# A change to a kernel

A Trainium2 kernel in raw Bass. Each change is traced through the code before it is run; then its result is given, and at the end why.

## The inputs

From the reference program:

~~~python
kernel_name = 'mk_gnn_preln_d4_gnn_r32_cd4fd2'
~~~

The reference program's inputs, by name, type and shape:

~~~text
x: float32 [3125, 64]
src: int32 [53125]
dst: int32 [53125]
edge_attr_64: float32 [53125, 64]
edge_weight: float32 [53125]
L1_gnn_W: float32 [64, 64]
L1_gnn_b: float32 [64]
L2_gnn_W_self: float32 [64, 64]
L2_gnn_W_neigh: float32 [64, 64]
L3_gnn_msg_W1: float32 [192, 128]
L3_gnn_msg_b1: float32 [128]
L3_gnn_msg_W2: float32 [128, 64]
L3_gnn_msg_b2: float32 [64]
L3_gnn_node_W1: float32 [128, 128]
L3_gnn_node_b1: float32 [128]
L3_gnn_node_W2: float32 [128, 64]
L3_gnn_node_b2: float32 [64]
L3_gnn_ln_scale: float32 [64]
L3_gnn_ln_offset: float32 [64]
~~~

## The kernel

This version passes the check below. Parts that the changes do not touch are left out, as marked.

~~~python
from contextlib import ExitStack
import concourse.bass as bass
from concourse import mybir
F32 = mybir.dt.float32
F16 = mybir.dt.float16
BF16 = mybir.dt.bfloat16
I32 = mybir.dt.int32
ALU = mybir.AluOpType
ACT = mybir.ActivationFunctionType
AX = mybir.AxisListType
N = 3125
E = 53125
D = 64
HID = 128
P = 128
# ... lines 16 to 18 left out
T = -(-E // P)
# ... lines 20 to 24 left out
ROUNDS = -(-NC // 4)
# ... lines 26 to 32 left out
PAIRS = T // 2
PW = 20
PC = NC * PW
PS = 8
# ... lines 37 to 39 left out
ITB = PAIRS // PS
# ... lines 41 to 45 left out
TK = T + KC
# ... lines 47 to 51 left out
HIGH = -(-N // SPAN)
# ... lines 53 to 65 left out
NB = (T - IT1 * Q * G) // (2 * PS)
T1 = IT1 * Q * G
SC = PS * PW
SS = 16
KEYS = 3224
SUMS1 = Q * IT1 + PS * NB
# ... lines 72 to 92 left out
assert len(SUM_AT) == Q * IT1 and max(SUM_AT) < NB * Q
# ... lines 94 to 107 left out
assert {c for b in EARLY_AT for c in EARLY_AT[b] if b <= NB - 4} == {*range(READY[0]), *range(SIDE, SIDE + READY[1])}
assert max(EARLY_AT) == NB - 3 and (NB - 1) % 2 == 1
assert PAIRS == PS * ITB and AW % 2 == 0 and AW >= WIDE and THR >= NC
# ... lines 111 to 113 left out
def general_path(nc, sem, base_row, x, src, dst, edge_attr, edge_weight, w1, b1, w2s, w2n, mw1, mb1, mw2, mb2,
                 nw1, nb1, nw2, nb2, ln_scale, ln_offset, out):
    with ExitStack() as ctx:
        def sb(name, shape, dt=F32):
            return ctx.enter_context(nc.sbuf_tensor(name, shape, dt))
        table = nc.dram_tensor("general_table", [N, D], F32, kind="Internal").ap()
        pr_table = nc.dram_tensor("general_pr_table", [N + W, HID], F32, kind="Internal").ap()
        drel_flat = nc.dram_tensor("general_drel_flat", [T * P], F32, kind="Internal").ap()
# ... lines 122 to 185 left out
        ld_edges, ld_x, ld_w = sem("ld_edges"), sem("ld_x"), sem("ld_w")
        fills = sem("fills")
# ... lines 188 to 211 left out
        ev = sem
        def on_sync(sp):
            sp.dma_start(xs[:, :, :], x.rearrange("(p c) d -> p c d", c=NC)).then_inc(ld_x, 16)
# ... lines 215 to 227 left out
            for a, b in loads:
                sp.dma_start(a, b).then_inc(ld_w, 16)
# ... lines 230 to 232 left out
            sp.wait_ge(fills, 7)
# ... lines 234 to 241 left out
            def l3_loads(it, q, base, edges):
                sp.wait_ge(seg_done[q], 1 + PASS_L3 * IT + it)
                if edges == G * P:
                    sp.dma_start(X[:, q, :, D:2 * D],
                                 edge_attr[bass.ds(base * P, G * P), :].rearrange("(j e) d -> e j d", e=P)).then_inc(edges_loaded[q], 16)
# ... lines 247 to 253 left out
                sp.dma_start(drel_bc[:, q, :], drel_flat[bass.ds(base * P, G * P)].partition_broadcast(P)).then_inc(drel_loaded[q], 16)
                _, nodes = nc.values_load_multi_w_load_instructions(
                    base_row[0:1, bass.ds(base, G)], engines=[sp.engine], min_val=0, max_val=N - 1,
                    skip_runtime_bounds_check_because="dst holds node numbers")
                for j in range(G):
                    sp.dma_start(prw[:, q, j, :], pr_table[bass.ds(nodes[j], W), :]).then_inc(prw_loaded[q], 16)
            with sp.Fori(0, IT - 1) as it:
# ... lines 261 to 267 left out
        def on_gpsimd(pool):
# ... lines 269 to 275 left out
            pool.affine_select(out=ident[:, :], in_=ident[:, :], compare_op=ALU.not_equal, fill=1.0,
                               base=0, pattern=[[-1, P]], channel_multiplier=1).then_inc(fills, 1)
            pool.tensor_copy(iota_row[:, :], iota_i[:, :]).then_inc(fills, 1)
            pool.tensor_copy(iota_p[:, :], iota_ip[:, :]).then_inc(fills, 1)
            pool.memset(ones_row[:, :], 1.0).then_inc(fills, 1)
            pool.memset(neg_half[:, :], -0.5).then_inc(fills, 1)
            pool.memset(ow[:, :, :, :], 1.0).then_inc(fills, 1)
            pool.memset(X[:, :, :, :], 0.0).then_inc(fills, 1)
# ... lines 284 to 286 left out
            def gathers(g):
                pool.wait_ge(table_stored, 16 * (g + 1))
                with pool.Fori(0, IT) as it:
                    for q in range(Q):
                        pool.wait_ge(idx_ready[q], g * IT + it + 1)
                        pool.wait_ge(seg_done[q], 1 + (g + 1) * IT + it)
                        pool.sem_inc(gathers_begun, 1)
# ... lines 294 to 297 left out
            pool.wait_ge(fills, 7)
# ... lines 299 to 316 left out
        def on_scalar(act):
            for free in x_t_ready + hid_ready + msg_ready:
                act.sem_inc(free, 1)
            def copy_idx(n, g, it, q):
                act.wait_ge(seg_done[q], 1 + n)
                nc.scalar.copy(idx[:, q, :], src_i[:, bass.ds(it * (Q * G) + q * G, G)]).then_inc(idx_ready[q], 1)
            act.wait_ge(ev("edge_cols"), 3)
            act.wait_ge(fills, 7)
            with act.Fori(0, IT) as it:
                for q in range(Q):
                    act.wait_ge(seg_done[q], 1 + it)
                    nc.scalar.copy(ow[:, q, :, 1], wcol[:, bass.ds(it * (Q * G) + q * G, G)]).then_inc(ev(f"ow_ready{q}"), 1)
            for g in range(5):
                with act.Fori(0, IT) as it:
# ... lines 331 to 342 left out
            act.sem_inc(ev("pr_ready"), 1)
            with act.Fori(0, IT) as it:
# ... lines 345 to 373 left out
        def on_tensor(pe):
            for free in seg_done + hid_done + msg_done:
                pe.sem_inc(free, 1)
            def edge_pass(n0, lhs, more=None):
                with pe.Fori(0, IT) as it:
# ... lines 379 to 406 left out
            pe.wait_ge(fills, 7)
# ... lines 408 to 413 left out
            pe.wait_ge(ld_w, 16 * 20)
# ... lines 415 to 429 left out
            turn_acc("sum_ps3")
            pe.wait_ge(ev("conv1_in"), 1)
# ... lines 432 to 462 left out
            with pe.Fori(0, IT) as it:
# ... lines 464 to 522 left out
        def on_vector(dve):
            dve.sem_inc(acc_step, Q * G)
# ... lines 525 to 551 left out
            def edge_pass(n, weighted=False, acc=acc_t, rows=D, l3=False):
                with dve.Fori(0, IT) as it:
                    for q in range(Q):
                        base = it * (Q * G) + q * G
                        dve.wait_ge(seg_done[q], 1 + n * IT + it)
                        for j in range(G):
                            t = base + j
                            if weighted:
                                op = dve.tensor_scalar(onehot[:, q, j, :], iota_row[:, :], drel[:, bass.ds(t, 1)], wcol[:, bass.ds(t, 1)],
                                                       ALU.is_equal, ALU.mult)
                            else:
                                op = dve.tensor_scalar(onehot[:, q, j, :], iota_row[:, :], drel[:, bass.ds(t, 1)], None, ALU.is_equal)
# ... lines 564 to 567 left out
                    for q in range(Q):
                        base = it * (Q * G) + q * G
                        bank = q % 2 if l3 else q
                        _, nodes = nc.values_load_multi_w_load_instructions(
                            base_row[0:1, bass.ds(base, G)], engines=[dve.engine], min_val=0, max_val=N - 1,
                            skip_runtime_bounds_check_because="dst holds node numbers")
                        dve.wait_ge(seg_done[q], 1 + n * IT + it + 1)
                        for j in range(G):
                            dve.wait_ge(acc_step, Q * G + n * T + base + j)
                            window = acc[:, bass.ds(nodes[j], W)]
# ... lines 578 to 590 left out
            dve.wait_ge(ld_x, 16)
            dve.wait_ge(fills, 7)
# ... lines 593 to 613 left out
            for g in range(3):
                clear_acc()
                dve.sem_inc(table_ready, 1)
# ... lines 617 to 628 left out
            dve.sem_inc(table_ready, 1)
            edge_pass(PASS_L1, weighted=True)
            dve.wait_ge(ev("sum_ps3"), 1)
            dve.wait_ge(table_stored, 16 * 4)
            dve.tensor_tensor(cur[:, :, :], cur[:, :, :], big_nodes, ALU.add).then_inc(ev("conv1_in"), 1)
# ... lines 634 to 645 left out
            dve.sem_inc(table_ready, 1)
            dve.sem_inc(ev("h_L2"), 1)
# ... lines 648 to 659 left out
            dve.sem_inc(table_ready, 1)
            dve.sem_inc(ev("h_L3"), 1)
            edge_pass(PASS_L3, l3=True)
            dve.wait_ge(ev("y1_used"), ROUNDS)
            link(dve.tensor_tensor(total[:, :, :], big_nodes, per_feature(nb2_bc), ALU.add))
            normalize(cur[:, :, :], total[:, :, :])
            link(dve.tensor_tensor(cur[:, :, :], cur[:, :, :], per_feature(scale_bc), ALU.mult))
            link(dve.tensor_tensor(cur[:, :, :], cur[:, :, :], per_feature(offset_bc), ALU.add))
            link(dve.tensor_tensor(hs[:, :, :], hs[:, :, :], cur[:, :, :], ALU.add))
            dve.tensor_tensor(xs[:, :, :], xs[:, :, :], hs[:, :, :], ALU.add).then_inc(ev("out_ready"), 1)
        return {'sync': on_sync, 'gpsimd': on_gpsimd, 'scalar': on_scalar, 'tensor': on_tensor, 'vector': on_vector}
def dense_path(nc, sem, base_row, pair_row, x, src, dst, edge_attr, edge_weight, w1, b1, w2s, w2n, mw1, mb1, mw2, mb2,
               nw1, nb1, nw2, nb2, ln_scale, ln_offset, out):
    with ExitStack() as ctx:
        def sb(name, shape, dt=F32):
            return ctx.enter_context(nc.sbuf_tensor(name, shape, dt))
        table = nc.dram_tensor("table", [NPAD, D], F32, kind="Internal").ap()
# ... lines 677 to 682 stand in the diff
        carved = {"prep": 0, "l3": 0}
        def carve(phase, n):
            at = carved[phase]
            carved[phase] = at + n
            assert at + n <= NC * AW // 2
            return a_words[:, at:at + n]
        raw_dst, raw_src, raw_w = (carve("prep", 4 * P) for _ in range(3))
        group_base, pair_base, next_base = (carve("prep", 4).bitcast(I32) for _ in range(3))
        assert carved["prep"] <= EARLY
        raw_dst, raw_src = raw_dst.bitcast(I32), raw_src.bitcast(I32)
        src_lo, src_hi = (carve("prep", 4 * P).bitcast(I32) for _ in range(2))
        drel_t, src_t, dst_t, key_r_t, key_l_t, key_b_t, key_rest = (carve("prep", 4 * P) for _ in range(7))
        src_low = carve("prep", 4 * P).bitcast(I32)
        drel_16, low_16 = (carve("prep", 2 * P).bitcast(F16) for _ in range(2))
# ... lines 697 to 707 left out
        iota_8 = sb("iota_8", [P, P, 8], F16)
        iota_r = sb("iota_r", [P, PC], F16)
        chunk_start = sb("chunk_start", [P, NC])
        ones = sb("ones", [P, 1])
        odd = sb("odd", [P, 1], I32)
# ... lines 713 to 732 left out
        small = pair[:, 3 * TK:NC * D].bitcast(F16)
        key_b = small[:, 0:PAIRS]
        xs_h = xs[:, 0:NC - 1, :].rearrange("p c d -> p (c d)").bitcast(F16)
# ... lines 736 to 755 left out
        acc_h = acc_mem[:, :].bitcast(F16)
        hot_l_at = 8 * PC
        keys_at = hot_l_at + 2 * 8 * P
        hot_l = [m.rearrange("p (v k) -> p v k", k=8) for m in
# ... lines 760 to 762 left out
        key_l = acc_h[:, 2 * (KEYS + TK):2 * (KEYS + TK) + T]
        assert keys_at // 2 + THR <= KEYS and N + GW <= NPAD <= KEYS and RP <= P
        half = NC * 2 * D
        x_parts = [m.bitcast(F16)[:, 0:half].rearrange("p (s k d) -> p s k d", k=2, d=D)
                   for m in (acc_mem[:, 0:half // 2], pair[:, 0:half // 2])]
        sums_t = acc_mem[:, half // 2:half // 2 + 2 * 4 * P].rearrange("p (r e) -> p r e", r=2)
        acc_t = acc_mem[0:D, :]
        h_t = acc_mem[D:2 * D, 0:NPAD]
        cur_h = cur[:, :, :].rearrange("p c d -> p (c d)").bitcast(F16)
# ... lines 772 to 786 left out
        drel_bc = carve("l3", Q * G * P // 2)[0:RP, :].bitcast(F16).rearrange("p (q e) -> p q e", q=Q)
# ... lines 788 to 794 left out
        h_parts = carve("l3", NC * D).bitcast(F16).rearrange("p (k c f) -> p k c f", k=2, f=D)
        keys = carve("l3", NM * P // 2).bitcast(F16).rearrange("p (u e) -> p u e", u=NM)
        hot_low = carve("l3", NM * 2 * P).bitcast(F16).rearrange("p (u m e) -> p u m e", u=NM, m=4)
        chunk_of = carve("l3", NM * (HIGH + 1)).rearrange("p (u s) -> p u s", u=NM)[:, :, 0:HIGH]
        picked = carve("l3", HIGH * D).rearrange("p (s f) -> p s f", f=D)
# ... lines 800 to 813 left out
        early_parts = [m.rearrange("p (s k d) -> p s k d", k=2, d=D) for m in
                       (iota_8[:, :, :].rearrange("p a k -> p (a k)"), acc_mem[:, KEYS:KEYS + 8 * D].bitcast(F16))]
        late_parts = cur_h[:, 0:len(LATE_CHUNKS) * 2 * D].rearrange("p (s k d) -> p s k d", k=2, d=D)
        turn2_at = len(LATE_CHUNKS) * D
        turn2_ring = cur[:, :, :].rearrange("p c d -> p (c d)")[:, turn2_at:turn2_at + 2 * 4 * P].rearrange("p (r e) -> p r e", r=2)
        assert turn2_at + 2 * 4 * P <= NC * D and KEYS + 8 * D <= (8 * PC + 2 * 8 * P + 4 * TK) // 2
        def part3(s):
            if s in LATE_CHUNKS:
                return late_parts[:, LATE_CHUNKS.index(s), :, :]
            return early_parts[s >= SIDE][:, s - SIDE * (s >= SIDE), :, :]
        def spare(n):
            return wcol[:, 0:n * D].rearrange("p (c d) -> p c d", d=D)
        spilled_words = a_words[:, SS * AW // 2:]
        spill = nc.dram_tensor("spilled_adjacency", [P, NC - SS, AW], F16, kind="Internal").ap()
        place = [0]
        def carve1(n):
            at = place[0]
            place[0] = at + n
# ... lines 832 to 842 stand in the diff
        seg = ctx.enter_context(nc.psum_tensor("seg", [P, 4, 512], F32))
        big_nodes = big[:, :, :].rearrange("p a b -> p (a b)")[:, 0:NC * D].rearrange("p (c d) -> p c d", d=D)
        banks = [big[:, b, :] for b in range(4)] + [seg[:, b, :] for b in range(4)]
        ld_edges, ld_x, ld_w, ld_l3 = sem("dense_ld_edges"), sem("dense_ld_x"), sem("dense_ld_w"), sem("ld_l3")
        fills = sem("dense_fills")
        pads = sem("dense_pads")
        drel_stored = sem("drel_stored")
        lanes_ready, hot_r_ready = sem("lanes_ready"), sem("hot_r_ready")
# ... lines 851 to 856 stand in the diff
        edges_loaded = [sem(f"edges_loaded{q}") for q in range(Q)]
        drel_loaded = [sem(f"drel_loaded{q}") for q in range(Q)]
        prw_loaded = [sem(f"prw_loaded{q}") for q in range(Q)]
        onehot_t_ready = [sem(f"onehot_t_ready{q}") for q in range(Q)]
        transposed = [sem(f"transposed{r}") for r in range(2)]
        x_t_ready = [sem(f"x_t_ready{r}") for r in range(2)]
        hid_done = [sem(f"hid_done{r}") for r in range(2)]
        hid_ready = [sem(f"hid_ready{r}") for r in range(2)]
        msg_done = [sem(f"msg_done{r}") for r in range(2)]
        msg_ready = [sem(f"msg_ready{r}") for r in range(2)]
        acc_step = sem("acc_step")
        dve_chain = sem("dve_chain")
        pool_chain = sem("pool_chain")
        table_ready, table_stored = sem("table_ready"), sem("table_stored")
        tail_loaded = sem("tail_loaded")
        ev = sem
# ... lines 873 to 889 left out
        def load_nodes(eng, row, at, n, top):
            _, v = nc.values_load_multi_w_load_instructions(
                row[0:1, bass.ds(at, n)], engines=[eng.engine], min_val=0, max_val=top,
# ... lines 893 to 899 left out
        def tile_widths(dve):
            dve.tensor_scalar(odd[:, :], iota_43[:, :], 1, None, ALU.bitwise_and).then_inc(ev("widths_ready"), 1)
            dve.wait_ge(ev("widths_ready"), 1)
            dve.tensor_scalar(shift[:, :], odd[:, :], float(SHIFT), None, ALU.mult).then_inc(ev("widths_ready"), 1)
            dve.tensor_scalar(width[:, :], odd[:, :], float(SECOND - FIRST), float(FIRST), ALU.mult, ALU.add).then_inc(ev("widths_ready"), 1)
        def load_edges(sp):
# ... lines 906 to 913 left out
            sp.dma_start(xs[:, 0:NC - 1, :], x[0:(NC - 1) * P, :].rearrange("(c p) d -> p c d", p=P)).then_inc(ld_x, 16)
            sp.wait_ge(ev("x_padded"), 1)
            sp.dma_start(xs[0:LASTN, NC - 1, :], x[(NC - 1) * P:N, :]).then_inc(ld_x, 16)
            for a, b in ((w1_sb[0:D, :], w1), (w1_sb[D:2 * D, :], w1), (w2_cat[:, 0:D], w2n), (w2_cat[:, D:2 * D], w2s),
                         (b1_bc[:, :], b1.partition_broadcast(P))):
                sp.dma_start(a, b).then_inc(ld_w, 16)
        def early_done(eng):
            eng.wait_ge(ld_edges, 13 * 16)
            eng.wait_ge(bases_loaded, 8 * 16)
            eng.wait_ge(ld_x, 32)
            eng.wait_ge(ld_w, 16 * 5)
            eng.wait_ge(fills, FILLS)
        def load_bases(act):
            act.wait_ge(pads, 4)
            for c in range(4):
                tiles = min(P, T - c * P)
                act.dma_start(pair_base[0:tiles, c:c + 1],
                              bass.AP(dst.tensor, c * P * P, [[2 * P, tiles // 2], [0, 2], [1, 1]]),
                              allow_slow_non_contiguous=True).then_inc(bases_loaded, 16)
                after = min(P, T - 1 - c * P)
                act.dma_start(next_base[0:after, c:c + 1],
                              bass.AP(dst.tensor, (c * P + 1) * P, [[P, after], [1, 1]]),
                              allow_slow_non_contiguous=True).then_inc(bases_loaded, 16)
            load_rows(act, raw_w, edge_weight)
            act.wait_ge(fills, FILLS - 1)
            nc.scalar.copy(st_d[:, 0:1], ones[:, :]).then_inc(fills, 1)
        def on_sync(sp):
            for many, rows, flat in ((1, drel_16, drel_flat), (2, low_16, low_flat)):
                sp.wait_ge(ev("rows_16_ready"), many)
# ... lines 943 to 956 stand in the diff
            sp.wait_ge(ev("parts_ready"), len(PIECES) + 2 * ROUNDS + 3)
            sp.wait_ge(table_ready, 3)
            sp.dma_start(table_nodes[:, HALVES[0], :], hs[:, HALVES[0], :]).then_inc(table_stored, 16)
            sp.wait_ge(ev("adjacency_over"), 1)
            sp.dma_start(mw1_r, mw1[D:2 * D, :]).then_inc(ev("mw1_r_loaded"), 16)
            for a, b in ((mw1_se[0:D, :], mw1[0:D, :]), (mw1_se[D:2 * D, :], mw1[2 * D:3 * D, :]),
                         (mb1_sb, mb1.rearrange("(p a) -> p a", a=1)), (mw2_sb, mw2),
                         (nw1_ah[0:D, :], nw1[D:2 * D, :]), (nw1_ah[D:2 * D, :], nw1[0:D, :]),
                         (nb1_sb, nb1.rearrange("(p a) -> p a", a=1)), (nw2_sb, nw2),
                         (nb2_bc, nb2.partition_broadcast(P)),
                         (scale_bc, ln_scale.partition_broadcast(P)), (offset_bc, ln_offset.partition_broadcast(P)),
                         *((mb2_sb[r * D:(r + 1) * D, :], mb2.rearrange("(p a) -> p a", a=1)) for r in range(2))):
                sp.dma_start(a, b).then_inc(ld_l3, 16)
            sp.wait_ge(table_ready, 4)
            sp.dma_start(table_nodes[:, HALVES[1], :], hs[:, HALVES[1], :]).then_inc(table_stored, 16)
            def load_keys(m, tile, u):
                sp.wait_ge(senders_ready, m + 1)
                sp.dma_start(keys[:, u, :], low_flat[bass.ds(tile * P, P)].partition_broadcast(P)).then_inc(keys_loaded[u], 16)
# ... lines 975 to 978 left out
            def edge_loads(it, q, base, edges):
                sp.wait_ge(hid_done[q % 2], 1 + 2 * it + q // 2)
                if edges == G * P:
                    sp.dma_start(X[:, q, :, D:2 * D],
                                 edge_attr[bass.ds(base * P, G * P), :].rearrange("(j e) d -> e j d", e=P)).then_inc(edges_loaded[q], 16)
# ... lines 984 to 990 left out
                sp.dma_start(drel_bc[:, q, :], drel_flat[bass.ds(base * P, G * P)].partition_broadcast(RP)).then_inc(drel_loaded[q], 16)
            def node_loads(q, base):
                node = load_nodes(sp, base_row, base, 1, N - 1)[0]
                sp.dma_start(prw[:, q, :], pr_table[bass.ds(node, GW), :].rearrange("r (k h) -> (r k) h", k=3)).then_inc(prw_loaded[q], 16)
            sp.wait_ge(drel_stored, 64)
            sp.wait_ge(ev("x_cleared"), 1)
# ... lines 997 to 1007 left out
            with sp.Fori(1, IT - 1) as it:
# ... lines 1009 to 1025 left out
        def pad_edges(pool):
# ... lines 1027 to 1035 left out
            pool.affine_select(out=ident[:, :], in_=ident[:, :], compare_op=ALU.not_equal, fill=1.0,
                               base=0, pattern=[[-1, P]], channel_multiplier=1).then_inc(fills, 1)
            for tile, pattern, per_partition in (
                    (starts, [[SUB, THR]], 0), (iota_p[:, :], [[1, 1]], 1), (iota_8[:, :, :], [[1, P], [0, 8]], 0),
                    (iota_43[:, :], [[1, 1]], 43), (iota_r[:, :], [[1, PC]], 0), (chunk_start[:, :], [[P, NC]], 0)):
                pool.iota(tile, pattern, base=0, channel_multiplier=per_partition,
                          allow_small_or_imprecise_dtypes=True).then_inc(fills, 1)
            pool.memset(ones[:, :], 1.0).then_inc(fills, 1)
            pool.memset(hot_l[1], 0.0).then_inc(fills, 1)
        def on_gpsimd(pool):
# ... lines 1046 to 1093 left out
            pool.sem_inc(ev("w_parts_ready"), 1)
# ... lines 1095 to 1097 left out
            def chunk_distance(c):
                firsts = load_nodes(pool, first_row, c * SUBS, SUBS, T)
                pool.wait_ge(hot_d_ready, c)
                for u in range(SUBS):
                    pool.tensor_tensor(rel[:, u * KS:(u + 1) * KS], dst_c[:, bass.ds(firsts[u], KS)],
                                       chunk_start[:, bass.ds(c, 1)].broadcast_to([P, KS]), ALU.subtract).then_inc(ev("rel_ready"), 1)
                pool.wait_ge(hot_d_used, c)
                for u in range(SUBS):
                    pool.tensor_copy(w_near[:, u * KS:(u + 1) * KS, :], w_parts[:, bass.ds(firsts[u], KS), :]).then_inc(ev("w_near_ready"), 1)
            chunk_distance(0)
            with pool.Fori(1, NC) as c:
# ... lines 1109 to 1118 left out
            pool.memset(X[:, Q - 1, :, :], 0.0).then_inc(ev("x_cleared"), 1)
            pool.iota(iota_4, [[P, 4]], base=0, channel_multiplier=1, allow_small_or_imprecise_dtypes=True).then_inc(ev("chooser_ready"), 1)
            pool.wait_ge(ev("x_cleared"), 1)
# ... lines 1122 to 1124 left out
        def steps(eng, stages, between=lambda s: None):
            longest = max(lag for lag, _ in stages)
# ... lines 1127 to 1133 left out
            with eng.Fori(peeled, IT) as it:
# ... lines 1135 to 1141 left out
        def on_scalar(act):
            for free in x_t_ready + hid_ready + msg_ready:
                act.sem_inc(free, 1)
            act.sem_inc(window_kept, 4)
# ... lines 1146 to 1148 left out
            nc.scalar.copy(drel_16, drel_t).then_inc(ev("rows_16_ready"), 1)
# ... lines 1150 to 1152 left out
            act.wait_ge(ev("src_low_ready"), 1)
            nc.scalar.copy(low_16, src_low).then_inc(ev("rows_16_ready"), 1)
# ... lines 1155 to 1160 left out
            nc.scalar.activation(cur[:, :, :], total, ACT.Square).then_inc(ev("squares0"), 1)
            act.wait_ge(ev("edges_cleared"), 1)
            def keep_windows(it, degrees):
                bases = load_nodes(act, pair_row, it * PS, PS, N - 1)
                for k in range(PS):
                    act.wait_ge(window_built, it * PS + (PS + 1 + k))
                    act.wait_ge(window_kept, it * PS + (k + 4))
                    nc.scalar.copy(A[:, :, bass.ds(bases[k], PW)],
                                   big[:, k % 4, 0:PC].rearrange("p (s d) -> p s d", d=PW)).then_inc(window_kept, 1)
                    if degrees and k == PS - 2:
                        act.wait_ge(hot_d_used, it)
                        nc.scalar.copy(deg[:, bass.ds(it - 1, 1), :], seg[:, 0:1, 0:4]).then_inc(ev("deg_kept"), 1)
            keep_windows(0, False)
            with act.Fori(1, ITB) as it:
# ... lines 1175 to 1181 left out
                    act.wait_ge(ev("turn2_used"), place - 1)
                nc.scalar.copy(turn2_ring[:, place % 2, 0:n], banks[TURN_BANK][:, 0:n]).then_inc(ev("h_t_L2"), 1)
            def copy_sums(n):
                for k in range(ROUNDS):
                    cols = min(4 * P, WIDE - 4 * k * P)
                    act.wait_ge(ev("sums_ps"), n * ROUNDS + k + 1)
                    if n * ROUNDS + k >= 2:
                        act.wait_ge(ev("sums_nodes"), n * ROUNDS + k - 1)
                    nc.scalar.activation(sums_t[:, k % 2, 0:cols], seg[:, 2 + k % 2, 0:cols], ACT.Copy,
                                         scale=1.0 / SCALE).then_inc(ev("sums_t"), 1)
            def copy_sums2(place):
                cols = min(4 * P, WIDE - 4 * ROUND_OF[place] * P)
                act.wait_ge(ev("sums_ps"), 3 * ROUNDS + place + 1)
# ... lines 1195 to 1200 stand in the diff
                n = min(4, NC - 4 * k) * P
                act.wait_ge(ev("conv1_ps"), k + 1)
                nc.scalar.copy(acc_t[:, 4 * k * P:4 * k * P + n], seg[0:D, k % 2, 0:n]).then_inc(ev("conv1_t"), 1)
            def keep_block(b, buf, more):
                if b >= 2:
                    act.wait_ge(ev("applied"), b - 1)
                for k in range(PS):
                    act.wait_ge(window_built, b * PS + (ITB * PS + PS + 1 + k))
                    nc.scalar.copy(stage1[:, buf, :, k * PW:(k + 1) * PW],
                                   big[:, k % 4, 0:PC].rearrange("p (s d) -> p s d", d=PW)).then_inc(window_kept, 1)
                    if k % 2:
                        more(b, k // 2)
            def weigh_rows(it, q):
# ... lines 1214 to 1222 left out
            for b in range(NB):
# ... lines 1224 to 1284 left out
        def on_tensor(pe):
            for free in seg_done + hid_done + msg_done:
                pe.sem_inc(free, 1)
            for free in hid_done:
                pe.sem_inc(free, 1)
            pe.sem_inc(rows_made, NM)
            pe.sem_inc(window_built, PS)
            for free in transposed:
                pe.sem_inc(free, 2)
            pe.wait_ge(fills, FILLS)
# ... lines 1295 to 1312 left out
            pe.wait_ge(ld_w, 16 * 5)
# ... lines 1314 to 1324 left out
            def windows(it, degrees, odd, first=False):
                for k in range(PS):
                    h = 2 * odd + k // 4
                    if k % 4 == 0:
                        pe.wait_ge(lanes_ready, it * 2 + (k // 4 + 1))
                    pe.wait_ge(hot_r_ready, it * PS + (k + 1))
                    pe.wait_ge(window_kept, it * PS + (k + 1))
                    for j, (low, high) in enumerate(SUBWIN):
                        op = nc.tensor.matmul(pair_window(k)[:, :, low:high], hot_l[h][:, :, (2 * k + j) % 8],
                                              pair_hots(k % 4 if first else k, j),
                                              start=(j == 0), stop=True, skip_group_check=(j == 1))
                    if k or not first:
                        last = (4 * odd * 4 + 2 * k - 1) % 32
                        op = nc.tensor.matmul(pair_window(k)[:, :, 0], hot_l[last // 8][:, :, last % 8],
# ... lines 1339 to 1351 left out
            with pe.Fori(1, ITB // 2) as two:
                windows(two * 2, True, 0)
                windows(two * 2 + 1, True, 1)
# ... lines 1355 to 1375 left out
            def dense_sums(n):
# ... lines 1377 to 1383 left out
                for k in range(ROUNDS):
# ... lines 1385 to 1394 left out
                    op.then_inc(ev("sums_ps"), 1)
# ... lines 1396 to 1410 left out
            pe.wait_ge(ev("conv1_in"), 1)
# ... lines 1412 to 1419 left out
            def weigh_pairs(b, q):
                it = b + ITB
                for k in (2 * q, 2 * q + 1):
                    h = k // 4
                    if k % 4 == 0:
                        pe.wait_ge(lanes_ready, it * 2 + (h + 1))
                    pe.wait_ge(hot_r_ready, it * PS + (k + 1))
                    pe.wait_ge(window_kept, it * PS + (k + 1))
                    for j, (low, high) in enumerate(SUBWIN):
                        for m in range(2):
                            op = nc.tensor.matmul(pair_window(k)[:, :, low:high], hot_l1[:, h, m, :, (2 * k + j) % 8],
# ... lines 1431 to 1440 left out
            def apply_block(b, buf, q, early):
                if q == 0:
                    pe.wait_ge(window_kept, (b + ITB) * PS + (PS + 4))
# ... lines 1444 to 1463 left out
            for b in range(NB):
# ... lines 1465 to 1470 left out
            for q in range(Q):
                apply_block(NB - 1, (NB - 1) % 2, q, False)
# ... lines 1473 to 1487 left out
            for place in range(ROUNDS):
# ... lines 1489 to 1522 left out
                op.then_inc(ev("sums_ps"), 1)
# ... lines 1524 to 1528 left out
            for half, ks in enumerate((range(0, 3), range(3, ROUNDS))):
                pe.wait_ge(ev("h_L3"), half + 1)
# ... lines 1531 to 1563 left out
            def node_hidden(it, q):
# ... lines 1565 to 1568 left out
                pe.wait_ge(ev("node_weights_ready"), 1)
                nc.tensor.matmul(made[:, 0:P], nw1_ah, acc_mem[:, bass.ds(it * P - NODES_LAG * P, P)],
# ... lines 1571 to 1631 left out
        def on_vector(dve):
            dve.sem_inc(acc_step, Q)
            dve.sem_inc(senders_ready, NM)
            dve.sem_inc(rows_chosen, 1)
# ... lines 1636 to 1642 left out
            def invsqrt(root=st_b[:, :], square=st_a[:, :], step=st_d[:, :]):
# ... lines 1644 to 1646 left out
                for _ in range(3):
# ... lines 1648 to 1664 left out
            def plain_hots(it, q):
                if q % 2 == 0:
                    return
                dve.wait_ge(seg_done[q], it + (1 + IT1))
                dve.tensor_tensor(onehot3[:, q - 1:q + 1, :, :].rearrange("p q j w -> p (q j) w"),
                                  iota_r[:, 0:GW].rearrange("p (a w) -> p a w", a=1).broadcast_to([P, 2 * G, GW]),
                                  drel[:, bass.ds(it * (Q * G) + (q - 1) * G, 2 * G)].rearrange("p (j a) -> p j a", a=1).broadcast_to([P, 2 * G, GW]),
                                  ALU.is_equal).then_inc(onehot_ready[q], 1)
            def add_window(n, sums, it, q, steps_done, last=None):
                node = load_nodes(dve, base_row, it * (Q * G) + q * G, 1, N - 1)[0]
                dve.wait_ge(seg_done[q if last is None else last], it + (2 + n * IT1))
                dve.wait_ge(acc_step, steps_done)
                window = (acc_mem, acc_t)[n][:, bass.ds(node, GW)]
                dve.tensor_tensor(window, window, sums, ALU.add).then_inc(acc_step, 1)
            def weighted_lanes(b, h):
# ... lines 1680 to 1689 stand in the diff
                it = b + ITB
                for k in (2 * q, 2 * q + 1):
                    dve.wait_ge(window_built, it * PS + (k + 5))
                    for j, (low, high) in enumerate(SUBWIN):
                        t = b * (2 * PS) + (T1 + 2 * k + j)
                        wide = NC * (high - low)
                        op = dve.tensor_scalar(hot_r1[:, 2 * (k % 4) + j, 0:wide], iota_r[:, 0:wide], key_r[:, bass.ds(t, 1)],
                                               scale1[:, bass.ds(t, 1)], ALU.is_equal, ALU.mult)
                    op.then_inc(hot_r_ready, 1)
            def add_pairs(b, buf, half, steps_done):
                nodes = load_nodes(dve, pair_row, b * PS + (T1 // 2 + 4 * half), 4, N - 1)
                dve.wait_ge(ev("applied"), b + 1)
                for i in range(4):
                    k = 4 * half + i
                    dve.wait_ge(acc_step, steps_done + i)
                    window = acc_mem[:, bass.ds(nodes[i], PW)]
                    dve.tensor_tensor(window, window, seg[:, 2 + buf, k * PW:(k + 1) * PW], ALU.add).then_inc(acc_step, 1)
            def early_nodes(b, buf):
# ... lines 1708 to 1710 left out
                def part(v):
                    return v[:, bass.ds(first, n, apart)]
# ... lines 1713 to 1717 left out
                nodes = xs[:, bass.ds(first, n, apart), :]
# ... lines 1719 to 1728 left out
            def block_step(b, q):
                step, buf = b * Q + q, b % 2
                if b < NB and q % 2 == 0:
                    weighted_lanes(b, q // 2)
                if b < NB:
# ... lines 1734 to 1755 left out
            def node_of(v, it):
                return v[:, bass.ds(it - NODES_LAG, 1), :]
            def one_node(v):
                return v.rearrange("p (a d) -> p a d", a=1)
            def node_step(it, j, op):
                op.then_inc(ev("node_steps"), 1)
                dve.wait_ge(ev("node_steps"), it * NODE_STEPS + (j - NODES_LAG * NODE_STEPS))
            def node_norm(it, q):
# ... lines 1764 to 1766 left out
                node_step(it, 3, dve.tensor_reduce(st_c[:, bass.ds(it - NODES_LAG, 1)], squares, AX.X, ALU.add))
# ... lines 1768 to 1770 left out
            def choose_rows(it, q):
# ... lines 1772 to 1776 left out
                dve.tensor_scalar(chunk_of[:, u, :], iota_r[:, 0:HIGH], src_high[:, bass.ds(t, 1)], None, ALU.is_equal).then_inc(ev("chunk_found"), 1)
                dve.wait_ge(ev("chunk_found"), m + 1)
                dve.wait_ge(rows_made, m + (NM + 1))
                dve.tensor_tensor(picked, made.rearrange("p (s f) -> p s f", f=D),
                                  chunk_of[:, u, :].rearrange("p (s a) -> p s a", a=1).broadcast_to([P, HIGH, D]), ALU.mult).then_inc(ev("picked"), 1)
                dve.wait_ge(ev("picked"), m + 1)
                dve.wait_ge(transposed[q % 2], 1 + 2 * it + q // 2)
                op = dve.tensor_reduce(X[:, q, 2, 0:D], picked.rearrange("p s f -> p f s"), AX.X, ALU.add)
                if nodes_done(it, q, 1):
                    op = node_step(it, 1, dve.tensor_tensor(node_of(nb, it), node_rows.rearrange("p (a d) -> p a d", a=1), one_node(nb2_bc), ALU.add))
                    dve.sem_inc(rows_chosen, 1)
# ... lines 1788 to 1807 left out
            dve.wait_ge(fills, FILLS)
# ... lines 1809 to 1821 left out
            dve.tensor_scalar(src_low, raw_src, SPAN - 1, None, ALU.bitwise_and).then_inc(ev("src_low_ready"), 1)
# ... lines 1823 to 1826 left out
            dve.wait_ge(ld_x, 32)
# ... lines 1828 to 1830 left out
            dve.tensor_copy(key_r, banks[1][:, 0:TK])
            dve.tensor_copy(key_l, banks[2][:, 0:T])
            dve.memset(key_b[:, 0:1], NO_KEY)
            dve.tensor_copy(key_b[:, 1:PAIRS], banks[3][:, 1:T - 1].rearrange("p (q two) -> p q two", two=2)[:, :, 0])
            link(dve.tensor_copy(dst_c, banks[0][:, 0:TK]))
            dve.sem_inc(ev("keys_ready"), 1)
            dve.wait_ge(ev("counts_ps"), 1)
            link(dve.tensor_scalar(first_row[:, :], banks[7][0:1, P:P + THR], 1.0, 0.0, ALU.subtract, ALU.max))
            dve.sem_inc(ev("ranges_ready"), 1)
            def same_as(out_, keys, lanes, wide):
                return dve.tensor_tensor(out_, keys.rearrange("p (a k) -> p a k", a=1).broadcast_to([P, lanes, wide]),
                                         iota_8[:, 0:lanes, 0:wide], ALU.is_equal)
            def window_hots(it, degrees, odd, turn):
                for half in range(2):
# ... lines 1845 to 1850 stand in the diff
                        if turn >= 2:
                            dve.wait_ge(window_built, it * PS + (k + 1))
                        elif (turn == 0) == (k >= 4):
                            dve.wait_ge(window_built, it * PS + (k + 5))
                        for j, (low, high) in enumerate(SUBWIN):
                            at, wide = NC * FIRST * j, NC * (high - low)
                            op = dve.tensor_scalar(hot_r[k % 4 if turn == 0 else k][:, at:at + wide], iota_r[:, 0:wide],
                                                   key_r[:, bass.ds(it * (2 * PS) + 2 * k + j, 1)], None, ALU.is_equal)
                        op.then_inc(hot_r_ready, 1)
                        if degrees and k == 2:
                            dve.wait_ge(ev("rel_ready"), it * SUBS)
                            dve.wait_ge(hot_d_used, it - 1)
                            dve.tensor_tensor(hot_d, rel.rearrange("p (a k) -> p a k", a=1).broadcast_to([P, SUB, KD]),
                                              iota_d.rearrange("p v u k -> p v (u k)"), ALU.is_equal).then_inc(hot_d_ready, 1)
            window_hots(0, False, 0, 0)
            dve.wait_ge(ev("squares0"), 1)
            link(dve.tensor_reduce(st_c[:, :], cur[:, :, :], AX.X, ALU.add))
            dve.sem_inc(ev("variances0"), 1)
            dve.wait_ge(ev("centred0"), 1)
            window_hots(1, True, 1, 1)
            with dve.Fori(1, ITB // 2) as two:
                window_hots(two * 2, True, 0, 2)
                window_hots(two * 2 + 1, True, 1, 2)
# ... lines 1874 to 1886 left out
            for cols in PIECES:
                link(dve.scalar_tensor_tensor(cur[:, cols, :], total[:, cols, :], 0.0, per_node(st_b)[:, cols, :], ALU.max, ALU.mult))
                split_features(x_parts[0][:, cols, 0, :], x_parts[0][:, cols, 1, :], cur[:, cols, :])
                dve.sem_inc(ev("parts_ready"), 1)
            link(dve.memset(x_parts[1][LAST_ROWS:P, NC - 1, :, :], 0.0))
            link(dve.scalar_tensor_tensor(total, total, 0.0, per_node(st_a), ALU.max, ALU.mult))
            dve.wait_ge(ld_x, 48)
# ... lines 1894 to 1909 left out
            for n in range(3):
                for k in range(ROUNDS):
# ... lines 1912 to 1917 left out
                    dve.sem_inc(ev("sums_read"), 1)
                    if n:
                        link(dve.tensor_tensor(total[rows, cols, :], total[rows, cols, :], sums, ALU.add))
                    if n < 2:
# ... lines 1922 to 1924 left out
                        dve.sem_inc(ev("parts_ready"), 1)
# ... lines 1926 to 1929 left out
            variances(slice(0, NC))
            invsqrt()
            link(dve.tensor_tensor(st_b[:, :], st_b[:, :], dinv1[:, :], ALU.mult))
            for cols in HALVES:
                dve.scalar_tensor_tensor(cur[:, cols, :], cur[:, cols, :], 0.0, per_node(st_b)[:, cols, :],
                                         ALU.max, ALU.mult).then_inc(table_ready, 1)
            dve.wait_ge(table_ready, 2)
            dve.sem_inc(ev("conv1_in"), 1)
            dve.wait_ge(ev("spilled"), 16)
            dve.wait_ge(ev("sums_ps"), 3 * ROUNDS)
            weights = wcol[:, 0:T].bitcast(I32)
            dve.tensor_scalar(scale1.bitcast(I32), weights, -(1 << 23), None, ALU.bitwise_and)
            link(dve.tensor_scalar(mantissa.bitcast(I32), weights, (1 << 23) - 1, 137 << 23, ALU.bitwise_and, ALU.bitwise_or))
# ... lines 1943 to 1948 stand in the diff
            def scaled(cols):
                link(dve.scalar_tensor_tensor(hs[:, cols, :], hs[:, cols, :], 0.0, per_node(st_b)[:, cols, :], ALU.max, ALU.mult))
            def split3(cols, parts):
                split_features(parts[:, :, 0, :], parts[:, :, 1, :], hs[:, cols, :])
            sides = [(slice(at, at + READY[i]), early_parts[i][:, 0:READY[i], :, :]) for i, at in enumerate((0, SIDE))]
            for q in range(Q):
                block_step(0, q)
            dve.wait_ge(ev("conv1_t"), ROUNDS)
            dve.wait_ge(ev("lower_cleared"), 1)
            for b in range(1, NB):
                for q in range(Q):
                    block_step(b, q)
                if b == NB - 2:
                    roots1()
                    for cols, _ in sides:
                        link(dve.tensor_tensor(hs[:, cols, :], xs[:, cols, :], per_node(mean1)[:, cols, :], ALU.subtract))
                        scaled(cols)
            for q in range(Q):
                block_step(NB, q)
            for cols, parts in sides:
                split3(cols, parts)
                dve.sem_inc(ev("parts_ready"), 1)
            for half in range(2):
                add_pairs(NB - 1, (NB - 1) % 2, half, Q + SUMS1 - PS + 4 * half)
# ... lines 1973 to 2001 left out
            dve.sem_inc(ev("parts_ready"), 1)
            scaled(slice(SIDE + READY[1], NC))
            split3(slice(SIDE + READY[1], NC), late_parts[:, SIDE - 8:len(LATE_CHUNKS), :, :])
            dve.sem_inc(ev("parts_ready"), 1)
            link(dve.memset(nb[:, NC - 1, :], 0.0))
            def neighbours(place):
# ... lines 2008 to 2013 left out
                dve.sem_inc(ev("nb_ready"), 1)
# ... lines 2015 to 2020 left out
            def scale_rows(part):
# ... lines 2022 to 2027 left out
                dve.sem_inc(ev("h_L3"), 1)
# ... lines 2029 to 2042 left out
            dve.sem_inc(ev("adjacency_over"), 1)
# ... lines 2044 to 2047 left out
            dve.sem_inc(ev("h_parts_ready"), 1)
# ... lines 2049 to 2059 left out
            dve.sem_inc(ev("pr_ready"), 1)
# ... lines 2061 to 2083 left out
            dve.sem_inc(ev("node_weights_ready"), 1)
            steps(dve, [(1, receivers), (5, message), (0, senders), (4, plain_hots), (0, node_norm),
                        (7, add_windows),
                        (0, choose_rows)],
                  between)
            scaled_out(0)
            cols = OUTS[1]
            dve.wait_ge(ev("y1_used"), 1)
            link(dve.tensor_tensor(nb[:, cols, :], big[:, 0, 0:4 * D].rearrange("p (c d) -> p c d", d=D), last_nodes(nb2_bc), ALU.add))
            link(dve.tensor_tensor(cur[:, cols, :], nb[:, cols, :], nb[:, cols, :], ALU.mult))
            link(dve.tensor_reduce(st_c[:, cols], cur[:, cols, :], AX.X, ALU.add))
            link(dve.tensor_tensor(nb[:, cols, :], nb[:, cols, :], last_nodes(scale_bc), ALU.mult))
            last_norm(1)
            scaled_out(1)
        return {'chunk_start': chunk_start, 'tile_widths': tile_widths, 'load_edges': load_edges, 'load_bases': load_bases, 'pad_edges': pad_edges, 'early_done': early_done, 'sync': on_sync, 'gpsimd': on_gpsimd, 'scalar': on_scalar, 'tensor': on_tensor, 'vector': on_vector}
# ... lines 2099 to 2105 stand in the diff
        sems = {}
        def sem(name):
            if name not in sems:
                sems[name] = ctx.enter_context(nc.semaphore(name))
            return sems[name]
        base_row = ctx.enter_context(nc.sbuf_tensor("base_row", [1, T + G], I32))
        pair_row = ctx.enter_context(nc.sbuf_tensor("pair_row", [1, PAIRS], I32))
        crowded = ctx.enter_context(nc.sbuf_tensor("crowded", [1, 1], I32))
        base_loaded, base_steps, crowded_ready = sem("base_loaded"), sem("base_steps"), sem("crowded_ready")
        with nc.sbuf_tensor("early_loads", [P, EARLY], F32), \
                nc.sbuf_tensor("tile_block", [1, T], I32) as tile_block, nc.sbuf_tensor("same", [1, 4, T], F32) as same:
            pass
        general = general_path(nc, lambda name: sem(SHARED.get(name, name)), base_row[:, :], *args)
        dense = dense_path(nc, sem, base_row[:, :], pair_row[:, :], *args)
        block = ctx.enter_context(nc.Block())
        def crowded_value(eng):
            eng.wait_ge(crowded_ready, 1)
            _, v = nc.values_load_multi_w_load_instructions(
# ... lines 2124 to 2127 left out
        def _(sp):
# ... lines 2129 to 2138 left out
        def _(pool):
# ... lines 2140 to 2156 left out
        def _(act):
# ... lines 2158 to 2164 left out
        def _(pe):
# ... lines 2166 to 2171 left out
        def _(dve):
# ... lines 2173 to 2188 left out
            dve.tensor_scalar(same[:, 0, T - 1:T], base_row[:, T1 - G:T1 - G + 1], PW - 0.5 - (SIDE * P - GW), None, ALU.add).then_inc(base_steps, 1)
# ... lines 2190 to 2204 left out
def kernel(**inputs):
# ... lines 2206 to 2211 left out
    for name in _INS:
        a = _np.ascontiguousarray(inputs[name])
        arrays[f"in_{name}_dram"] = a
        args.append(nc.dram_tensor(f"in_{name}_dram", a.shape, _mybir.dt.from_np(a.dtype), kind="ExternalInput").ap())
    for i, (shape, dtype) in enumerate(_OUTS):
        dt = _mybir.dt.from_np(_np.dtype(dtype))
        args.append(nc.dram_tensor(f"out_{i}_dram", shape, dt, kind="ExternalOutput").ap())
# ... lines 2219 to 2222 left out
~~~

## The check

Each version is built for the chip and then run in the instruction-level simulator with its race detector on. The run must end, and the outputs must be finite and agree with the reference within bounds. A version can fail by a data race, a semaphore race, a deadlock, NaN or inf, wrong values, a read of memory that it has not written, or a refusal by the build. The simulator fills memory that was never written with NaN and refuses most reads of bytes that still belong to an earlier tile.

## Change 1, to the kernel above

~~~diff
--- before.py
+++ after.py
@@ -677,6 +677,7 @@
         pr_table = nc.dram_tensor("pr_table", [NPAD, 3 * HID], BF16, kind="Internal").ap()
         table_nodes = table.rearrange("(c p) d -> p c d", p=P)
         drel_flat = nc.dram_tensor("drel_flat", [T * P], F16, kind="Internal").ap()
+        lanes_kept = nc.dram_tensor("lanes_kept", [2 * ITB, P, 8 * P], F16, kind="Internal").ap()
         low_flat = nc.dram_tensor("low_flat", [T * P], F16, kind="Internal").ap()
         A = sb("A", [P, NC, AW], F16)
         a_words = A[:, :, :].rearrange("p s d -> p (s d)").bitcast(F32)
@@ -832,11 +833,11 @@
             assert at + n <= (NC - SS) * AW // 2
             return spilled_words[:, at:at + n]
         stage1 = carve1(2 * NC * SC).rearrange("p (b s c) -> p b s c", b=2, s=NC)
-        lanes1 = carve1(4 * P).bitcast(F16).rearrange("p (v k) -> p v k", k=8)
+        lanes1 = [carve1(4 * P).bitcast(F16) for _ in range(2)]
         hot_l1 = carve1(2 * 2 * 4 * P).bitcast(F16).rearrange("p (h m v k) -> p h m v k", h=2, m=2, k=8)
         hot_r1 = carve1(8 * PC // 2).bitcast(BF16).rearrange("p (t c) -> p t c", t=8)
         scale1 = carve1(T)
-        mantissa = carve1(T)
+        mantissa = lanes1[1].bitcast(F32)[:, 0:T]
         mantissa_hi, mantissa_lo = (carve1(T // 2).bitcast(F16) for _ in range(2))
         scratch = a_words[:, NC * AW // 2 - NC * D:NC * AW // 2].rearrange("p (c d) -> p c d", d=D)
         big = ctx.enter_context(nc.psum_tensor("big", [P, 4, 512], F32))
@@ -851,6 +852,7 @@
         window_built, window_kept = sem("window_built"), sem("window_kept")
         hot_d_ready, hot_d_used = sem("hot_d_ready"), sem("hot_d_used")
         bases_loaded = sem("bases_loaded")
+        lanes_moved = [sem(f"lanes_moved{h}") for h in range(4)]
         gathered = [sem(f"gathered{q}") for q in range(Q)]
         onehot_ready = [sem(f"onehot_ready{q}") for q in range(Q)]
         seg_done = [sem(f"seg_done{q}") for q in range(Q)]
@@ -943,14 +945,37 @@
                 rows = rows.rearrange("p (c e) -> p c e", e=P)
                 sp.dma_start(flat[0:3 * P * P].rearrange("(c p e) -> p c e", p=P, e=P), rows[:, 0:3, :]).then_inc(drel_stored, 16)
                 sp.dma_start(flat[3 * P * P:T * P].rearrange("(p e) -> p e", e=P), rows[0:T - 3 * P, 3, :]).then_inc(drel_stored, 16)
+            def store_lanes(it, odd):
+                for half in range(2):
+                    sp.wait_ge(lanes_ready, it * 2 + (half + 1))
+                    sp.dma_start(lanes_kept[bass.ds(it * 2 + half, 1), :, :].rearrange("a p e -> p (a e)"),
+                                 hot_l[2 * odd + half].rearrange("p v k -> p (v k)")).then_inc(lanes_moved[2 * odd + half], 16)
+            store_lanes(0, 0)
+            store_lanes(1, 1)
+            with sp.Fori(1, ITB // 2) as two:
+                store_lanes(two * 2, 0)
+                store_lanes(two * 2 + 1, 1)
+            def load_lanes(b, half):
+                if b:
+                    sp.wait_ge(lanes_ready, (b + ITB) * 2 + (half - 1))
+                sp.dma_start(lanes1[half], lanes_kept[T1 // 8 + 2 * b + half, :, :]).then_inc(lanes_moved[half], 16)
+            for h in range(4):
+                sp.wait_ge(lanes_moved[h], ITB // 2 * 16)
             sp.wait_ge(window_kept, PAIRS + 4)
             sp.dma_start(xs[:, 0:NC - 1, :], x[0:(NC - 1) * P, :].rearrange("(c p) d -> p c d", p=P)).then_inc(ld_x, 16)
             sp.dma_start(spill, A[:, SS:NC, :]).then_inc(ev("spilled"), 16)
             for k, cols in enumerate(HALVES):
                 sp.wait_ge(table_ready, k + 1)
                 sp.dma_start(table_nodes[:, cols, :], cur[:, cols, :]).then_inc(table_stored, 16)
+            sp.wait_ge(ev("spilled"), 16)
+            sp.wait_ge(ev("sums_ps"), 3 * ROUNDS)
+            load_lanes(0, 0)
+            sp.wait_ge(ev("weights_split"), 1)
+            load_lanes(0, 1)
+            for b in range(1, NB):
+                for half in range(2):
+                    load_lanes(b, half)
             sp.wait_ge(ev("applied"), NB)
-            sp.wait_ge(ev("spilled"), 16)
             for k in ROUND_OF:
                 cols = slice(4 * k * P, min(4 * (k + 1) * P, WIDE))
                 sp.dma_start(A[:, SS:NC, cols], spill[:, :, cols]).then_inc(ev(f"reloaded{k}"), 16)
@@ -1195,6 +1220,8 @@
                 act.wait_ge(ev("sums_nodes"), 3 * ROUNDS + place - 1)
                 nc.scalar.activation(sums_t[:, place % 2, 0:cols], banks[SUM_BANKS[place]][:, 0:cols], ACT.Copy,
                                      scale=1.0 / SCALE).then_inc(ev("sums_t"), 1)
+            for h in range(2):
+                act.wait_ge(lanes_moved[h], ITB // 2 * 16)
             for n in range(3):
                 copy_sums(n)
             for k in range(ROUNDS):
@@ -1680,10 +1707,9 @@
                 it = b + ITB
                 tiles = bass.ds(b * (2 * PS) + (T1 + 8 * h), 8)
                 dve.wait_ge(window_built, it * PS + (5 + 4 * h))
-                same_as(lanes1, key_l[:, tiles], P, 8).then_inc(ev("lanes_plain"), 1)
-                dve.wait_ge(ev("lanes_plain"), b * 2 + (h + 1))
+                dve.wait_ge(lanes_moved[h], (b + 1 + ITB // 2) * 16)
                 for m, part in enumerate((mantissa_hi, mantissa_lo)):
-                    op = dve.tensor_tensor(hot_l1[:, h, m, :, :], lanes1,
+                    op = dve.tensor_tensor(hot_l1[:, h, m, :, :], lanes1[h].rearrange("p (v k) -> p v k", k=8),
                                            part[:, tiles].rearrange("p (a k) -> p a k", a=1).broadcast_to([P, P, 8]), ALU.mult)
                 op.then_inc(lanes_ready, 1)
             def weighted_hots(b, q):
@@ -1845,6 +1871,7 @@
                     h = 2 * odd + half
                     if turn >= 2:
                         dve.wait_ge(window_built, it * PS + (4 * half - 3))
+                        dve.wait_ge(lanes_moved[h], it * 8 - 8 * odd)
                     same_as(hot_l[h], key_l[:, bass.ds(it * (2 * PS) + 8 * half, 8)], P, 8)
                     same_as(hot_b[h], key_b[:, bass.ds(it * PS + 4 * half, 4)], NC, 4).then_inc(lanes_ready, 1)
                     for k in range(4 * half, 4 * half + 4):
@@ -1943,6 +1970,7 @@
             link(dve.tensor_scalar(scale1, scale1, 1.0 / 1024, None, ALU.mult))
             link(dve.tensor_copy(mantissa_hi, mantissa))
             link(dve.tensor_tensor(mantissa_lo, mantissa, mantissa_hi, ALU.subtract))
+            dve.sem_inc(ev("weights_split"), 1)
             def roots1():
                 link(dve.tensor_scalar(st_a[:, :], st_c[:, :], 1.0 / D, EPS, ALU.mult, ALU.add))
                 invsqrt()
@@ -2099,7 +2127,8 @@
 SHARED = {"ld_edges": "rows_weighed", "sum_ps2": "early_steps", "ow_ready0": "pr_high", "ow_ready1": "pr_middle", "ow_ready2": "keys_loaded0", "ow_ready3": "keys_loaded1",
           "rstd_in": "senders_ready", "rstd_out": "rows_made", "self_out": "rows_chosen", "self_kept": "chunk_found",
           "neigh_out": "h_parts_ready", "acc_cleared": "rows2_read", "deg_ps": "chooser_ready", "pads": "sums_cleared",
-          "sum_ps0": "node_weights_ready", "sum_ps1": "node_steps", "ld_w": "picked", "fills": "rows_16_ready", "h_L2": "src_low_ready", "ld_x": "x_cleared", "sum_ps3": "squares0"}
+          "sum_ps0": "node_weights_ready", "sum_ps1": "node_steps", "ld_w": "picked", "fills": "rows_16_ready", "h_L2": "src_low_ready", "ld_x": "x_cleared", "sum_ps3": "squares0",
+          "idx_ready0": "lanes_moved0", "idx_ready1": "lanes_moved1", "idx_ready2": "lanes_moved2", "idx_ready3": "lanes_moved3"}
 def build(nc, *args):
     dst = args[2]
     with ExitStack() as ctx:
~~~

### Trace

1. The diff, hunk by hunk.
- A DRAM tensor `lanes_kept` `[2*ITB, P, 8*P]`, F16.
- `lanes1` becomes two carved F16 tiles of 4*P words; `mantissa` becomes a view of `lanes1[1]`.
- New semaphores `lanes_moved[0..3]`.
- Sync: `store_lanes` beside the window loop, `load_lanes` beside the block loop, new waits on `lanes_moved`, `spilled` and `sums_ps`; the old later `spilled` wait moves up.
- Scalar: waits on `lanes_moved[0..1]` before `copy_sums`.
- Vector: `weighted_lanes` drops `same_as` and `lanes_plain`, and waits on `lanes_moved[h]`.
- `window_hots`: a wait before `hot_l[h]` is rewritten.
- `weights_split` is raised after `mantissa_lo`.
- `SHARED` maps `idx_ready0..3` onto `lanes_moved0..3`.

2. Sizes and indices. E = 53125 gives T = 416, PAIRS = 208, ITB = 26, ITB // 2 = 13. So `lanes_kept` has 52 slabs. A store writes slab `it*2 + half`, from tiles 16*it + 8*half onward (`key_l[:, bass.ds(it * (2 * PS) + 8 * half, 8)]`). A load reads slab `T1 // 8 + 2*b + half`, whose tiles start at T1 + 16*b + 8*half provided 8 divides T1. The removed line read exactly `T1 + 8*h + b*16`. NB = (416 - T1)/16, so the last load names slab 51. Slabs agree and stay in bounds. `hot_l` views end in k = 8 over `(v k)`, and the reader rearranges `lanes1[h]` the same way. Contents match the removed `same_as`: is_equal on the same keys.

3. Space in the carve. In words: stage1 2*25*160 = 8000, lanes1 1024, hot_l1 2048, hot_r1 2000, scale1 416, the two mantissa halves 416: 13904, formerly 13808. The limit is 9*AW/2. `A[:, :, bass.ds(bases[k], PW)]` with bases up to 3124 suggests AW of at least 3144, giving 14148. AW itself is left out; on that figure the assert holds by 244 words (976 bytes per partition). `scratch` is the tail of the same words, so offsets shifted under it. At AW = 3144 it begins at 12548, which already covered all of the live `scale1` (12560 onward) before the change, so a shift of at most 512 words creates no new class of overlap there. No use of `scratch` is printed.

4. Can `hot_l[h]` be overwritten while its store still reads it? The DVE waits `dve.wait_ge(lanes_moved[h], it * 8 - 8 * odd)` for turn 2. With it = 2*two + odd this is 16*two. First trip, two = 1: 16, meaning the store of it 0 (or 1 for odd) landed. Middle, two = 6: 96, six stores. Last, two = 12: 192, twelve stores. The thirteenth store follows, to 208. Turns 0 and 1 fill four distinct tiles, so they need none. Closed for the loop itself.

5. Does the store read finished bytes? It waits `lanes_ready >= it*2 + half + 1`. The increment sits on the `hot_b` op, issued after `same_as(hot_l[h], ...)` on the same engine; the tensor engine's printed wait on `lanes_ready` in `windows` uses the same signal for `hot_l`. The queue is strict FIFO by the Trainium skill's PSUM page, and the attached increment fires on completion of the later instruction. The store sees the written tile.

6. Could two DMAs share one semaphore in flight? The Trainium skill's DMA page warns that partial increments of a later transfer can fill an earlier count. Store n+1 on `lanes_moved[h]` needs a `lanes_ready` that the DVE raises only after seeing store n at full count. Load (0, half) follows the sync engine's `wait_ge(lanes_moved[h], 208)`. Load (b, half) follows a `lanes_ready` raised after the DVE saw load b-1 at `(b + 13)*16`. At most one transfer per semaphore is ever outstanding, so the warned-of mix does not arise.

7. After the loop, who overwrites `hot_l`? Tiles 0 and 1 lie in `acc_h` at halves 4000 to 6048, that is words 2000 to 3024. `sums_t` covers words 1600 to 2624, so the scalar engine's `copy_sums` writes over both tiles. The new scalar waits at 208 stand directly before it. `x_parts[0]` ends at word 1600 and does not touch them. Tiles 2 and 3 are placed in omitted lines; if they lie in `xs_h`, the xs reload is held by the four sync waits placed before it. That placement cannot be confirmed here.

8. DRAM read after write: all four semaphores reach 208 before any load is issued, and every store counts in one of them. The slabs are complete before they are read.

9. Is the destination of the loads free? `lanes1` lies in adjacency rows SS onward. The sync engine waits `spilled` 16, so the spill has read them, and `sums_ps` 3*ROUNDS, so the dense matmuls are past. These are the same two waits that precede the DVE's own `scale1` writes.

10. `mantissa` over `lanes1[1]`: 416 of 512 words. Its last printed reader is the linked `mantissa_lo` subtraction, then `dve.sem_inc(ev("weights_split"), 1)`. `link` itself is not printed, though `sem_inc` after `link` is how `parts_ready` hands tiles over. `load_lanes(0, 1)` waits for it; `load_lanes(0, 0)` goes to the other tile and may run early. The DVE first reads `lanes1[1]` at 224, load 14. Ordered both ways.

11. Block reuse. Entering block stage `lanes_ready` is 52. Block 0 half 0 makes it 53, half 1 makes it 54. `load_lanes(1, 0)` waits (1+26)*2 - 1 = 53 and `load_lanes(1, 1)` waits 54: exactly the consumer of the previous occupant. For general b the wait 52 + 2b + half - 1 is block b-1's half. Last b = NB-1 fits too. The increment is on the second multiply, so both reads are behind it.

12. Cycles. In the store loop the sync engine waits only on `lanes_ready`; the DVE's extra wait is on an earlier store. Of the next sync waits, the four on `lanes_moved[h]` are new and wait for the stores already issued; `window_kept`, then `table_ready`, were there before. Before the loads, `sums_ps` is needed by the DVE anyway, and `weights_split` comes from the DVE before its first `lanes_moved` wait. Load b waits for lanes b-1 and lanes b waits for load b: a forward chain. `applied` NB and the reloads follow. The reload over `lanes1` is ordered through `lanes_ready`, the matmuls and `applied`. No circle.

13. The remaining hunks. `lanes_plain` goes with its only printed wait, and `weights_split` takes a name. `idx_ready` sharing concerns two alternative paths, and dense prints no `idx_ready`. Operands are F16 SBUF on the DVE, and the DMAs are plain same-dtype copies, legal from the sync queue. The size-1 merge in `rearrange("a p e -> p (a e)")` moves along one slab with e contiguous; the builder's handling is unseen, but geometrically it is valid.

14. Weighing. No printed line leads to a fault. The riskiest new access is the store's read of `hot_l` against later writers, closed in the loop by the `it * 8 - 8 * odd` wait and afterwards by the scalar waits at 208. Residual doubt rests on where tiles 2 and 3 lie and on AW. The forecast is that the version passes.

Verdict before the run: it passes the check (chance of passing: 82 in 100).

### Result

The version passed the check. It also gave the right result on a Trainium2 chip.

## Why change 1 passed

A near version failed with a semaphore race:

~~~text
SemaphoreRace: DVE (I-16401) waits for semaphore $113 lanes_stored >= 16, which can be met by SP (I-470) (incremented it to 16) and also by SP (I-474) (incremented it to 48): on hardware the wait may pass after either.
~~~

From that version to this one (the hunks that bear on the fault; 4 others are left out):

~~~diff
--- before.py
+++ after.py
@@ -853,5 +853,5 @@
         hot_d_ready, hot_d_used = sem("hot_d_ready"), sem("hot_d_used")
         bases_loaded = sem("bases_loaded")
-        lanes_stored, lanes_loaded = sem("lanes_stored"), [sem(f"lanes_loaded{half}") for half in range(2)]
+        lanes_moved = [sem(f"lanes_moved{h}") for h in range(4)]
         gathered = [sem(f"gathered{q}") for q in range(Q)]
         onehot_ready = [sem(f"onehot_ready{q}") for q in range(Q)]
@@ -950,5 +950,5 @@
                     sp.wait_ge(lanes_ready, it * 2 + (half + 1))
                     sp.dma_start(lanes_kept[bass.ds(it * 2 + half, 1), :, :].rearrange("a p e -> p (a e)"),
-                                 hot_l[2 * odd + half].rearrange("p v k -> p (v k)")).then_inc(lanes_stored, 16)
+                                 hot_l[2 * odd + half].rearrange("p v k -> p (v k)")).then_inc(lanes_moved[2 * odd + half], 16)
             store_lanes(0, 0)
             store_lanes(1, 1)
@@ -959,5 +959,7 @@
                 if b:
                     sp.wait_ge(lanes_ready, (b + ITB) * 2 + (half - 1))
-                sp.dma_start(lanes1[half], lanes_kept[T1 // 8 + 2 * b + half, :, :]).then_inc(lanes_loaded[half], 16)
+                sp.dma_start(lanes1[half], lanes_kept[T1 // 8 + 2 * b + half, :, :]).then_inc(lanes_moved[half], 16)
+            for h in range(4):
+                sp.wait_ge(lanes_moved[h], ITB // 2 * 16)
             sp.wait_ge(window_kept, PAIRS + 4)
             sp.dma_start(xs[:, 0:NC - 1, :], x[0:(NC - 1) * P, :].rearrange("(c p) d -> p c d", p=P)).then_inc(ld_x, 16)
@@ -1869,5 +1872,5 @@
                     if turn >= 2:
                         dve.wait_ge(window_built, it * PS + (4 * half - 3))
-                        dve.wait_ge(lanes_stored, it * 32 + (16 * half - 48))
+                        dve.wait_ge(lanes_moved[h], it * 8 - 8 * odd)
                     same_as(hot_l[h], key_l[:, bass.ds(it * (2 * PS) + 8 * half, 8)], P, 8)
                     same_as(hot_b[h], key_b[:, bass.ds(it * PS + 4 * half, 4)], NC, 4).then_inc(lanes_ready, 1)
~~~

The place most easily broken is the completion count of the lane stores, since several are queued while the vector engine wants to rewrite `hot_l[h]`. In the near version every store incremented one semaphore, and the vector engine waited `dve.wait_ge(lanes_stored, it * 32 + (16 * half - 48))`. At it = 2, half 0 that is 16. The message says this wait can be met by I-470 (to 16) and also by I-474 (to 48). The first is likely the store of tile 0 and the other a later store.

The rule comes from the message and from the Trainium skill's page on DMA: transfers finish independently, so a count short of the total on a semaphore shared by transfers in flight, whose increments are not ordered, does not tell which one landed. The overwrite of `hot_l[0]` could then precede the end of its own store.

Here each tile has its semaphore, `.then_inc(lanes_moved[2 * odd + half], 16)`, with the wait `it * 8 - 8 * odd`: 16 at it = 2 and at it = 3. The next store into that semaphore needs `lanes_ready`, raised only after this wait, so one transfer per semaphore is outstanding. Loads reuse numbers 0 and 1 only after `sp.wait_ge(lanes_moved[h], ITB // 2 * 16)`, that is 208.

The trace in hindsight. Step 6 decided it, with step 4's counts: 16, 96 and 192 for two = 1, 6, 12, and 208 at the end, recount correctly. Step 11's 53 and 54 also hold. Two phrases are loose. Step 12 puts `weights_split` before the vector engine's first `lanes_moved` wait, which holds only for the block stage, since `window_hots` waits on `lanes_moved[h]` earlier. Step 10's "load 14" is the fourteenth transfer on that semaphore and its first load. Neither changes the verdict. Step 3 rested on a guessed AW of 3144, and step 7 left the place of `hot_l[2]` and `hot_l[3]` open. Step 10 relied on the unprinted `link`, and step 13 on the builder's handling of the merged view. The pass shows that the space assert held and the view was accepted, and that the simulator saw no race on those two tiles. The correct chip run is one observation of the output.

To carry over. When a change adds DMA stores from a ring of tiles that are rewritten while stores are in flight, check that, for each wait guarding a rewrite, every increment of its semaphore that it does not count is ordered after the wait or after the increments it counts.
